# Second-half layer norm and router transposes regrouped into two halves, with unused names and semaphores tidied

A Trainium2 kernel in raw Bass, reviewed for correctness before it was run.

## The reference

~~~python
import numpy as np
import jax
import jax.numpy as jnp
def _softmax(x, axis=-1):
    return jax.nn.softmax(x, axis=axis)
def _gelu(x):
    return jax.nn.gelu(x, approximate=True)
def _silu(x):
    return jax.nn.silu(x)
def _sigmoid(x):
    return jax.nn.sigmoid(x)
def _layernorm(x, axis=-1, eps=1e-05):
    m = jnp.mean(x, axis=axis, keepdims=True)
    v = jnp.var(x, axis=axis, keepdims=True)
    return (x - m) / jnp.sqrt(v + eps)
def _scatter_add(tgt, idx, src, axis=0):
    return tgt.at[idx].add(src)
def _segment_sum(src, seg, n):
    return jax.ops.segment_sum(src, seg, n)
kernel_name = 'mk_xattn_ffn_d1_seqx_r8_5c8827'
def setup_inputs(seed: int=0):
    np.random.seed(seed)
    _w = jnp.asarray
    def _rec_inputs():
        import jax
        import jax.numpy as jnp
        _rk = jax.random.key(seed)
        x = -0.0003929 + 0.9999 * jax.random.normal(jax.random.fold_in(_rk, 1), (1, 1024, 128), jnp.float32)
        _lenS = 1024 - jax.random.randint(jax.random.fold_in(_rk, 7), (1,), 0, max(1, 1024 // 4) + 1, jnp.int32)
        _lenS2 = 6404 - jax.random.randint(jax.random.fold_in(_rk, 8), (1,), 0, max(1, 6404 // 4) + 1, jnp.int32)
        _ctx_1024P = jax.random.normal(jax.random.fold_in(_rk, 11), (1, 16, 128), jnp.float32)
        _ctx_1024c = jax.random.dirichlet(jax.random.fold_in(_rk, 511), 0.3 * jnp.ones((16,), jnp.float32), (1, 6404))
        _ctx_1024t = jnp.einsum('bsk,bkd->bsd', _ctx_1024c, _ctx_1024P)
        _ctx_1024t = _ctx_1024t * jax.lax.rsqrt(jnp.mean(jnp.square(_ctx_1024t)) + 1e-12) * 0.953939
        ctx_1024 = -1.39393e-06 + 0.999914 * (_ctx_1024t + 0.3 * jax.random.normal(jax.random.fold_in(_rk, 611), (1, 6404, 128), jnp.float32))
        return (x, ctx_1024)
    x, ctx_1024 = _rec_inputs()
    def _L0_xattn_setup():
        import jax, jax.numpy as jnp
        import numpy as np
        B, C_LEN, Q_LEN, D = (8, 256, 64, 128)
        key = jax.random.key(seed)
        ks = jax.random.split(key, 10)
        scale = 1.0 / np.sqrt(D)
        return {'c': jax.random.normal(ks[0], (B, C_LEN, D), dtype=jnp.float32), 'q': jax.random.normal(ks[1], (B, Q_LEN, D), dtype=jnp.float32), 'w_cq': jax.random.normal(ks[2], (D,), dtype=jnp.float32) * scale, 'b_cq': jax.random.normal(ks[3], (), dtype=jnp.float32) * scale, 'w_c': jax.random.normal(ks[4], (D,), dtype=jnp.float32) * scale, 'b_c': jax.random.normal(ks[5], (), dtype=jnp.float32) * scale, 'w_q': jax.random.normal(ks[6], (D,), dtype=jnp.float32) * scale, 'b_q': jax.random.normal(ks[7], (), dtype=jnp.float32) * scale, 'W_l': jax.random.normal(ks[8], (D, 4 * D), dtype=jnp.float32) * (1.0 / np.sqrt(4 * D)), 'b_l': jax.random.normal(ks[9], (D,), dtype=jnp.float32) * (1.0 / np.sqrt(4 * D))}
    _L0_xattn_all = _L0_xattn_setup()
    _L0_xattn_in = {k: v for k, v in _L0_xattn_all.items() if k in ('w_cq', 'b_cq', 'w_c', 'b_c', 'w_q', 'b_q', 'W_l', 'b_l')}
    del _L0_xattn_all
    def _L0_ffn_setup():
        import jax, jax.numpy as jnp
        import numpy as np
        B, S, H, F, E = (4, 256, 128, 512, 8)
        key = jax.random.key(seed)
        ks = jax.random.split(key, 8)
        s = 1.0 / np.sqrt(H)
        sf = 1.0 / np.sqrt(F)
        return {'x': jax.random.normal(ks[0], (B, S, H), jnp.float32), 'wr': jax.random.uniform(ks[1], (H, E), jnp.float32, -s, s), 'br': jax.random.uniform(ks[2], (E,), jnp.float32, -s, s), 'w1': jax.random.uniform(ks[3], (E, H, F), jnp.float32, -s, s), 'b1': jax.random.uniform(ks[4], (E, F), jnp.float32, -s, s), 'w2': jax.random.uniform(ks[5], (E, F, H), jnp.float32, -sf, sf), 'b2': jax.random.uniform(ks[6], (E, H), jnp.float32, -sf, sf)}
    _L0_ffn_all = _L0_ffn_setup()
    _L0_ffn_in = {k: v for k, v in _L0_ffn_all.items() if k in ('wr', 'br', 'w1', 'b1', 'w2', 'b2')}
    del _L0_ffn_all
    return {'x': x, 'ctx_1024': ctx_1024, 'L0_xattn_w_cq': _L0_xattn_in['w_cq'], 'L0_xattn_b_cq': _L0_xattn_in['b_cq'], 'L0_xattn_w_c': _L0_xattn_in['w_c'], 'L0_xattn_b_c': _L0_xattn_in['b_c'], 'L0_xattn_w_q': _L0_xattn_in['w_q'], 'L0_xattn_b_q': _L0_xattn_in['b_q'], 'L0_xattn_W_l': _L0_xattn_in['W_l'], 'L0_xattn_b_l': _L0_xattn_in['b_l'], 'L0_ffn_wr': _L0_ffn_in['wr'], 'L0_ffn_br': _L0_ffn_in['br'], 'L0_ffn_w1': _L0_ffn_in['w1'], 'L0_ffn_b1': _L0_ffn_in['b1'], 'L0_ffn_w2': _L0_ffn_in['w2'], 'L0_ffn_b2': _L0_ffn_in['b2']}
def reference(x, ctx_1024, L0_xattn_w_cq, L0_xattn_b_cq, L0_xattn_w_c, L0_xattn_b_c, L0_xattn_w_q, L0_xattn_b_q, L0_xattn_W_l, L0_xattn_b_l, L0_ffn_wr, L0_ffn_br, L0_ffn_w1, L0_ffn_b1, L0_ffn_w2, L0_ffn_b2):
    import jax
    import jax.numpy as jnp
    def _L0_xattn_ref(c, q, w_cq, b_cq, w_c, b_c, w_q, b_q, W_l, b_l):
        import jax, jax.numpy as jnp
        import numpy as np
        B, C_LEN, Q_LEN, D = (8, 256, 64, 128)
        cq = jnp.einsum('bcd,bqd,d->bcq', c, q, w_cq) + b_cq
        s = (c @ w_c + b_c)[:, :, None] + (q @ w_q + b_q)[:, None, :] + cq
        a = jax.nn.softmax(s, axis=2)
        c2q_att = jnp.einsum('bcq,bqd->bcd', a, q)
        b_att = jax.nn.softmax(jnp.max(s, axis=2), axis=1)
        q2c_att = jnp.einsum('bc,bcd->bd', b_att, c)[:, None, :]
        x = jnp.concatenate([c, c2q_att, c * c2q_att, c * q2c_att], axis=-1)
        z = x @ W_l.T + b_l
        return z
    def _L0_ffn_ref(x, wr, br, w1, b1, w2, b2):
        import jax, jax.numpy as jnp
        import numpy as np
        B, S, H, F, E = (4, 256, 128, 512, 8)
        scores = jnp.einsum('bsh,he->bse', x, wr) + br
        expert_id = jnp.argmax(scores, axis=-1)
        h = jnp.einsum('bsh,ehf->ebsf', x, w1) + b1[:, None, None, :]
        h = jax.nn.gelu(h, approximate=False)
        y = jnp.einsum('ebsf,efh->ebsh', h, w2) + b2[:, None, None, :]
        one_hot = jax.nn.one_hot(expert_id, E, dtype=x.dtype)
        out = jnp.einsum('ebsh,bse->bsh', y, one_hot)
        return out
    x = x + _L0_xattn_ref(_layernorm(x, axis=-1), ctx_1024, L0_xattn_w_cq, L0_xattn_b_cq, L0_xattn_w_c, L0_xattn_b_c, L0_xattn_w_q, L0_xattn_b_q, L0_xattn_W_l, L0_xattn_b_l)
    x = x + _L0_ffn_ref(_layernorm(x, axis=-1), L0_ffn_wr, L0_ffn_br, L0_ffn_w1, L0_ffn_b1, L0_ffn_w2, L0_ffn_b2)
    return x
_drawn_inputs = setup_inputs
def setup_inputs(seed=0):
    import zlib
    import numpy as np
    out = dict(_drawn_inputs(seed))
    spreads = {}
    factors = {'L0_ffn_b1': 3.742}
    for name, (base, spread) in spreads.items():
        noise = np.random.default_rng([zlib.crc32(name.encode()), seed]).standard_normal(out[name].shape)
        drawn = base * np.exp(spread * noise) if base else spread * noise
        out[name] = jnp.asarray(drawn.astype(out[name].dtype))
    for name, factor in factors.items():
        out[name] = (out[name] * factor).astype(out[name].dtype)
    return out
~~~

## The kernel before

This version passed the check below.

Parts that the change does not touch are left out, as marked.

~~~python
import concourse.bass as bass
from concourse import mybir
from contextlib import ExitStack
import math
F32 = mybir.dt.float32
F16 = mybir.dt.float16
I32 = mybir.dt.int32
ACT = mybir.ActivationFunctionType
ALU = mybir.AluOpType
AX = mybir.AxisListType
P = 128
def build(nc, x, ctxT, ctx, w_cq, w_c, w_q, b3, wlT, b_l, wr, br, w1, b1, w2, b2, out):
    N, D = x.shape
    Q = ctx.shape[0]
    E, _, F = w1.shape
    T = N // P
    QT = -(-Q // P)
    QF = Q // P
    QTAIL = Q - QF * P
    QP = QT * P
    FC = F // P
    CH = 512
    NCH = -(-Q // CH)
    GR = 2 * CH
    NG = -(-Q // GR)
    TW = GR // P
    TAILP = QP - (NG - 1) * GR
    GS = 16.0
    LIFT = 14 * math.log(2.0)
    EPS = 1e-5
    WC = E * F // (T // 2)
    NB = T + E - 1
    ROUTE_CONSTS = 17
    ROW = 2 * D + 1
    NOWHERE = 1 << 20
    RING = 3
    XRE = E * F + (F + D) + (F + D) // 2
    LAG = 4
    def cols(k, size):
        return k * size, min((k + 1) * size, Q)
    def tiles(e):
        return range(e * TW, min((e + 1) * TW, QT))
    es = ExitStack()
    with es:
        def sb(name, shape, dt=F32):
            return es.enter_context(nc.sbuf_tensor(name, shape, dt))
        def sem(name):
            return es.enter_context(nc.semaphore(name))
# ... lines 49 to 58 left out
        S = sb("S", [P, Q])
# ... lines 60 to 62 left out
        PT = sb("PT", [P, 2 * QT, P], F16)
# ... lines 64 to 115 left out
        def carve(n, dt=F32):
            at[0] += n
            return S[:, at[0] - n:at[0]].bitcast(dt) if dt != F32 else S[:, at[0] - n:at[0]]
        xblk = carve(RING * D).rearrange("p (r d) -> p r d", d=D)
        rest = carve(NB * (D + 1)).rearrange("p (b w) -> p b w", w=D + 1)
        hf = carve(RING * F).rearrange("p (r f) -> p r f", f=F)
        more = carve(E * T).rearrange("p (a b) -> p a b", b=T)
        rank = carve(T * E).rearrange("p (a b) -> p a b", b=E)
        rsc = carve(T * E).rearrange("p (a b) -> p a b", b=E)
        cand = carve(T * E).rearrange("p (a b) -> p a b", b=E)
        past = carve(NB * E).rearrange("p (a b) -> p a b", b=E)
        oneh = carve(T * E // 2, F16).rearrange("p (a b) -> p a b", b=E)
        nblk, sblk, eblk = carve(E), carve(E), carve(E)
        posf, rmx, bexpf = carve(T), carve(T), carve(NB)
        pos, bexp = carve(T, I32), carve(NB, I32)
        Pc = Phl[:, :, :, :].rearrange("p r a w -> p (r a w)")
        hp = Pc[:, 0:RING * 2 * F].rearrange("p (r a f) -> p r a f", r=RING, a=2)
        xTp = Pc[:, RING * 2 * F:RING * 2 * F + RING * 2 * P].rearrange("p (r a w) -> p r a w", r=RING, a=2)
        x2n = pay[:, :, 0:D]
        x1 = pay[:, :, D:2 * D]
        x2T = Pf[:, 0, 0:N]
        yf = stageT[:, 0:RING * D].rearrange("p (r d) -> p r d", d=D)
        yt = stageT[:, RING * D:2 * RING * D].rearrange("p (r d) -> p r d", d=D)
        x_sb = Pf[:, 0, :].rearrange("p (t d) -> p t d", d=D)
        b12f = stageT[0:40, E * F:E * F + F + D]
        b12t = stageT[0:40, E * F + F + D:E * F + F + D + (F + D) // 2].bitcast(F16)
        psS = [es.enter_context(nc.psum_tensor(f"psS{i}", [P, GR], F32)) for i in range(3)]
        psX = es.enter_context(nc.psum_tensor("psX", [P, CH], F32))
        psO = es.enter_context(nc.psum_tensor("psO", [P, CH], F32))
        psA = [psO, psX]
        x_landed = sem("x_landed")
        x_re_landed = sem("x_re_landed")
        x_re_ready = sem("x_re_ready")
        small_landed = sem("small_landed")
        qT_landed = [sem(f"qT_landed{n}") for n in range(NG)]
        qn_landed = [sem(f"qn_landed{n}") for n in range(NG)]
        qtail_landed = sem("qtail_landed")
        late_landed = sem("late_landed")
        w_landed = [sem(f"w_landed{k}") for k in range(T)]
        out_landed = sem("out_landed")
        consts_ready = sem("consts_ready")
        tail_zeroed = sem("tail_zeroed")
        var_ready = sem("var_ready")
        sqrt_ready = sem("sqrt_ready")
        rstd_ready = sem("rstd_ready")
        x2n_pool_ready = sem("x2n_pool_ready")
        c_ready = sem("c_ready")
        cT_in_psum = sem("cT_in_psum")
        g_ready = sem("g_ready")
        vecs16_ready = sem("vecs16_ready")
        cT_ready = sem("cT_ready")
        late_g_ready = sem("late_g_ready")
        late_gh_ready = sem("late_gh_ready")
        late_gl_ready = sem("late_gl_ready")
        qTh_ready = sem("qTh_ready")
# ... lines 171 to 230 left out
        xs = nc.dram_tensor("rows_by_expert", [NB * P, ROW], F32).ap()
        block = es.enter_context(nc.Block())
        psH = [psS[i][:, 0:CH] for i in range(RING)]
        psY = [psS[i][:, CH:CH + 2 * D] for i in range(RING)]
        psXT = [psX, psO, psX]
        H = T // 2
        GROUPS = ((0, H), (H, T - 1), (T - 1, T))
        TURNS = ((0, H), (H, T - 2), (T - 2, T - 1), (T - 1, T))
        aT_psum = [psS[2][:, 0:CH], psS[2][:, CH:GR], psS[2][:, CH:GR], psO[:, 0:P]]
        z_psum = [psS[0][:, 0:CH], psS[1][:, 0:CH], psO[:, P:P + D]]
        x2T_psum = [psS[2][:, 0:CH], psS[2][:, CH:GR], psX[:, 0:P]]
        cT_psum = [psO, psX]
        router_psum = psS[0][:, CH:CH + T * E]
        rank_psum, count_psum = psS[0][:, 0:T * E], psS[1][:, 0:E]
        POOL_LOW = (0, 2, 5)
        DVE_LOW = [n for n in range(NG) if n not in POOL_LOW]
        def ctx_rows(n):
            j0, j1 = n * 8, min(n * 8 + 8, QT)
            return stageN[:, j0 * D:j1 * D].rearrange("p (j d) -> p j d", d=D), j0, j1
        LOW_POOL = (3,)
        LOW_DVE = [e for e in range(NG) if e not in LOW_POOL]
        def wait_low(eng, t, e):
            if isinstance(t, int) and t == T - 1:
                eng.wait_ge(low_done, t * len(LOW_DVE) + e + 1)
            elif e in LOW_POOL:
                eng.wait_ge(low_pool_done, t * len(LOW_POOL) + LOW_POOL.index(e) + 1)
            else:
                eng.wait_ge(low_done, t * len(LOW_DVE) + LOW_DVE.index(e) + 1)
        def piece(e):
# ... lines 260 to 264 left out
        def _(sp):
# ... lines 266 to 293 left out
            def transpose(t, e, has_prev):
# ... lines 295 to 299 left out
                src, _, _, dst = piece(e)
                sp.dma_start_transpose(dst, src).then_inc(pT_landed[e], 16)
            for t in range(T):
                for e in range(NG):
# ... lines 304 to 313 left out
            for i in range(RING):
                sp.dma_start(xblk[:, i, :], xs[i * P:(i + 1) * P, 0:D]).then_inc(x_blk_landed[i], 16)
            sp.dma_start(rest[:, :, :],
                         xs.rearrange("(b p) w -> p b w", p=P)[:, :, D:ROW]).then_inc(rest_landed, 16)
            with sp.Fori(0, NB // RING - 1) as k:
                for i in range(RING):
                    sp.wait_ge(xT_in_psum, k * RING + i + 1)
                    sp.dma_start(xblk[:, i, :],
                                 xs[bass.ds((k * RING + RING + i) * P, P), 0:D]).then_inc(x_blk_landed[i], 16)
        NSMALL = 6
        NLATE = 2
        @block.gpsimd
        def _(pool):
            nc.gpsimd.memset(idf[:, :], 0.0).then_inc(consts_ready, 1)
            nc.gpsimd.memset(ones[:, :], 1.0).then_inc(consts_ready, 1)
            pool.wait_ge(consts_ready, 2)
            nc.gpsimd.affine_select(out=idf[:, :], in_=idf[:, :], compare_op=ALU.not_equal, fill=1.0, base=0,
                                    pattern=[[-1, P]], channel_multiplier=1).then_inc(consts_ready, 1)
            nc.gpsimd.memset(stageN[:, QF * D:QT * D], 0.0).then_inc(tail_zeroed, 1)
            nc.gpsimd.memset(Ptail[:, :, :], 0.0).then_inc(consts_ready, 1)
            for n in POOL_LOW:
                a, b = cols(n, GR)
                pool.wait_ge(qTh_ready, n + 1)
                nc.gpsimd.tensor_tensor(qTl[:, a:b], stageT[:, a:b], qTh[:, a:b],
                                        ALU.subtract).then_inc(qTl_pool_ready, 1)
            for n in range(NG):
                pool.wait_ge(qnh_ready, n + 1)
                src, j0, j1 = ctx_rows(n)
                nc.gpsimd.tensor_tensor(qn[:, j0:j1, 1, :], src, qn[:, j0:j1, 0, :],
                                        ALU.subtract).then_inc(qn_ready, 1)
            pool.wait_ge(late_gh_ready, 1)
            nc.gpsimd.tensor_tensor(gl[:, CH:N], g32[:, CH:N], gh[:, CH:N], ALU.subtract).then_inc(late_gl_ready, 1)
            step = [0]
            def then(ins):
                step[0] += 1
                ins.then_inc(route_consts, 1)
                pool.wait_ge(route_consts, step[0])
            def numbers(dst, n, pattern, base=0):
                then(nc.gpsimd.iota(ints[:, 0:n], pattern=pattern, base=base, channel_multiplier=0))
                then(nc.gpsimd.tensor_copy(dst, ints[:, 0:n]))
# ... lines 354 to 363 left out
            def low_piece(t, e):
                pool.wait_ge(high_done, t * NG + e + 1)
                _, hi, lo, _ = piece(e)
                nc.gpsimd.tensor_tensor(lo, Pf[:, e % 3, 0:hi.shape[1]], hi, ALU.subtract).then_inc(low_pool_done, 1)
            for e in LOW_POOL:
                low_piece(0, e)
            pool.wait_ge(b12_landed, 64)
            then(nc.gpsimd.memset(b12[:, :], 0.0))
            then(nc.gpsimd.tensor_copy(b12[0:E, :], b12f[0:E, :]))
            then(nc.gpsimd.tensor_copy(b12t[32:32 + E, :], b12f[32:32 + E, :]))
            nc.gpsimd.tensor_tensor(b12[32:32 + E, :], b12f[32:32 + E, :], b12t[32:32 + E, :],
                                    ALU.subtract).then_inc(b12_ready, 1)
            pool.wait_ge(b12_ready, 1)
            nc.gpsimd.memset(empty[:, :], 0.0).then_inc(empty_ready, 1)
            pool.wait_ge(empty_ready, 1)
            nc.gpsimd.iota(empty[:, 2 * D:ROW].bitcast(I32), pattern=[[0, 1]], base=NOWHERE,
                           channel_multiplier=0).then_inc(empty_ready, 1)
# ... lines 381 to 384 left out
            def split(n):
                parts, at = (w1p, n * WC) if n < H else (w2p, (n - H) * WC)
                src = stageT[:, at:at + WC]
                pool.wait_ge(w_landed[n], 16)
                nc.gpsimd.tensor_copy(parts[:, 0, at:at + WC], src).then_inc(w_high, 1)
                pool.wait_ge(w_high, n + 1)
                nc.gpsimd.tensor_tensor(parts[:, 1, at:at + WC], src, parts[:, 0, at:at + WC],
                                        ALU.subtract).then_inc(w_low, 1)
            for e in LOW_POOL:
                low_piece(1, e)
            pool.wait_ge(x_re_landed, 16)
            pool.wait_ge(small_landed, 16 * NSMALL)
            nc.gpsimd.tensor_tensor(x_re, x_re, blr[:, :].unsqueeze(1).broadcast_to([P, T, D]),
                                    ALU.add).then_inc(x_re_ready, 1)
            split(0)
            for t in range(2, T - 1):
                for e in LOW_POOL:
                    low_piece(t, e)
                split(t - 1)
            split(T - 2)
            split(T - 1)
            pool.wait_ge(rstd_ready, 3)
            for t in range(H, T - 1):
                nc.gpsimd.tensor_scalar(x2n[:, t, :], x1[:, t, :], mv[:, t, 0:1], rstd[:, t:t + 1],
                                        ALU.subtract, ALU.mult).then_inc(x2n_pool_ready, 1)
            pool.wait_ge(x2n_pool_ready, T - 1 - H)
            pool.wait_ge(x2n_ready, H + 1)
            nc.gpsimd.tensor_copy(pay[:, :, 2 * D:ROW].bitcast(I32), token[:, :].unsqueeze(2)).then_inc(tokens_ready, 1)
            pool.wait_ge(tokens_ready, 1)
            pool.wait_ge(slots_emptied, 16 * (NB // RING))
            pool.wait_ge(pos_ready, 1)
            for t in range(T):
                pool.indirect_dma_start(out=xs, out_offset=bass.IndirectOffsetOnAxis(ap=pos[:, t:t + 1], axis=0),
                                        in_=pay[:, t, :], in_offset=None).then_inc(rows_sent, 16)
            for b in range(NB):
                i = b % RING
                pool.wait_ge(y_ready, b + 1)
                pool.indirect_dma_start(out=out, out_offset=bass.IndirectOffsetOnAxis(ap=ids[:, i:i + 1], axis=0),
                                        in_=yf[:, i, :], in_offset=None, bounds_check=N - 1,
                                        oob_is_err=False).then_inc(y_landed[i], 16)
            for i in range(RING):
                pool.wait_ge(y_landed[i], 16 * (NB // RING))
        @block.scalar
        def _(act):
# ... lines 429 to 433 left out
            act.dma_start(wrs[:, :], wr).then_inc(late_landed, 16)
            def deviation(n, t0, t1):
                act.wait_ge(var_ready, n)
                nc.scalar.activation(sc1[:, t0:t1], sc2[:, t0:t1], ACT.Sqrt).then_inc(sqrt_ready, 1)
            deviation(1, 0, T)
            for n in range(NG):
# ... lines 440 to 442 left out
            for n in range(NG):
# ... lines 444 to 446 left out
                src, j0, j1 = ctx_rows(n)
                nc.scalar.copy(qn[:, j0:j1, 0, :], src).then_inc(qnh_ready, 1)
            act.wait_ge(cT_in_psum, 2)
            act.wait_ge(g_ready, 2)
            for h in range(2):
                nc.scalar.copy(cT[:, h * CH:(h + 1) * CH], cT_psum[h][:, :]).then_inc(cT_ready, 1)
            act.wait_ge(vecs16_ready, 1)
            nc.scalar.activation(g32[:, CH:N], cT_psum[1][:, :], ACT.Identity, bias=vecs16[:, 1:2],
                                 scale=vecs16[:, 0:1]).then_inc(late_g_ready, 1)
            act.wait_ge(late_g_ready, 1)
            nc.scalar.copy(gh[:, CH:N], g32[:, CH:N]).then_inc(late_gh_ready, 1)
            def exp_piece(t, e):
                a, b = cols(e, GR)
# ... lines 460 to 487 left out
                exp_piece(T - 1, e)
                high(T - 1, e, True)
                if e == 2:
                    act.wait_ge(nM_ready, 1)
                    nc.scalar.activation(eb[:, :], Mrow[:, :], ACT.Exp, bias=nM[:, :],
                                         accum_out=es1[:, :]).then_inc(eb_ready, 1)
            act.wait_ge(eb_ready, 1)
            nc.scalar.activation(warm[:, 0:1], es1[:, :], ACT.Sqrt)
            deviation(2, 0, H)
            deviation(3, H, T - 1)
            deviation(4, T - 1, T)
            nc.scalar.activation(warm[:, 1:2], es1[:, :], ACT.Gelu)
            def x_high(b, i):
                act.wait_ge(xT_in_psum, b + 1)
                if not isinstance(b, int) or b >= RING:
                    act.wait_ge(h_in_psum, b - RING + 1)
                nc.scalar.copy(xTp[:, i, 0, :], psXT[i][:, 0:P]).then_inc(xT_high, 1)
            def hidden(b, i):
                act.wait_ge(h_in_psum, b + 1)
                if not isinstance(b, int) or b >= RING:
# ... lines 508 to 510 left out
                act.wait_ge(gelu_done, b + 1)
                nc.scalar.copy(hp[:, i, 0, :], hf[:, i, :]).then_inc(h_high, 1)
            for i in range(RING):
                x_high(i, i)
# ... lines 515 to 522 left out
        def _(dve):
            chain = [0]
            def link(ins):
                chain[0] += 1
                ins.then_inc(dve_chain, 1)
                dve.wait_ge(dve_chain, chain[0])
            norms = [0]
            def statistics(src, t0, t1):
                for t in range(t0, t1):
                    last = nc.vector.bn_stats(out=st[:, t, :], in_=src[:, t, :])
                link(last)
                for t in range(t0, t1):
                    last = nc.vector.bn_aggr(out=mv[:, t, :], in_=st[:, t, :])
                link(last)
            def inverse_deviation(t0, t1):
                r = slice(t0, t1)
                nc.vector.tensor_scalar(sc2[:, r], mv[:, r, 1], EPS, None, ALU.add).then_inc(var_ready, 1)
                norms[0] += 1
                dve.wait_ge(sqrt_ready, norms[0])
                link(nc.vector.reciprocal(rstd[:, r], sc1[:, r]))
                link(nc.vector.tensor_tensor(sc1[:, r], rstd[:, r], rstd[:, r], ALU.mult))
                link(nc.vector.tensor_tensor(sc1[:, r], sc1[:, r], sc2[:, r], ALU.mult))
                link(nc.vector.tensor_scalar(sc1[:, r], sc1[:, r], -0.5, 1.5, ALU.mult, ALU.add))
                nc.vector.tensor_tensor(rstd[:, r], rstd[:, r], sc1[:, r], ALU.mult).then_inc(rstd_ready, 1)
                dve.wait_ge(rstd_ready, norms[0])
            def normalise(src, dst, t0, t1, done):
                inverse_deviation(t0, t1)
                for t in range(t0, t1):
                    nc.vector.tensor_scalar(dst[:, t, :], src[:, t, :], mv[:, t, 0:1], rstd[:, t:t + 1],
                                            ALU.subtract, ALU.mult).then_inc(done, 1)
            dve.wait_ge(x_landed, 16)
            statistics(x_sb, 0, T)
            normalise(x_sb, c_sb, 0, T, c_ready)
            dve.wait_ge(small_landed, 16 * NSMALL)
            nc.vector.tensor_scalar(vecs16[:, :], vecs[:, 0:2], GS, None, ALU.mult).then_inc(vecs16_ready, 1)
            dve.wait_ge(vecs16_ready, 1)
            nc.vector.tensor_copy(b3r[:, :], b3s[:, :].broadcast_to([3, T])).then_inc(g_ready, 1)
            dve.wait_ge(cT_in_psum, 1)
            link(nc.vector.tensor_scalar(g32[:, 0:CH], cT_psum[0][:, :], vecs16[:, 0:1], vecs16[:, 1:2],
                                         ALU.mult, ALU.add))
            link(nc.vector.tensor_copy(gh[:, 0:CH], g32[:, 0:CH]))
            nc.vector.tensor_tensor(gl[:, 0:CH], g32[:, 0:CH], gh[:, 0:CH], ALU.subtract).then_inc(g_ready, 1)
            def low_qT(n):
                a, b = cols(n, GR)
                dve.wait_ge(qTh_ready, n + 1)
                nc.vector.tensor_tensor(qTl[:, a:b], stageT[:, a:b], qTh[:, a:b],
                                        ALU.subtract).then_inc(qTl_ready, 1)
            def scores(u, n, has_prev):
                a, b = cols(n, GR)
# ... lines 572 to 579 left out
            def row_max(u):
# ... lines 581 to 584 left out
                nc.vector.tensor_scalar(negb[:, bass.ds(u, 1)], mx[:, bass.ds(u, 1)], -1.0, LIFT,
                                        ALU.mult, ALU.add).then_inc(negb_ready, 1)
            def low(t, e):
                if e in LOW_POOL and not (isinstance(t, int) and t == T - 1):
                    return
                dve.wait_ge(high_done, t * NG + e + 1)
                _, hi, lo, _ = piece(e)
                nc.vector.tensor_tensor(lo, Pf[:, e % 3, 0:hi.shape[1]], hi, ALU.subtract).then_inc(low_done, 1)
            def attended(t, odd):
                nc.vector.tensor_reduce(out=Ls[:, :], in_=Lp[:, bass.ds(t * NG, NG)], axis=AX.X,
# ... lines 595 to 598 left out
                dve.wait_ge(pv_done, (t + 1) * NG)
                nc.vector.tensor_scalar(otmp[:, :], psA[odd][:, 0:D], Li[:, :], None, ALU.mult).then_inc(o_small, 1)
                dve.wait_ge(o_small, 3 * t + 3)
                nc.vector.scalar_tensor_tensor(out=a_sb[:, bass.ts(t, D)], in0=psA[odd][:, D:2 * D], scalar=Li[:, :],
                                               in1=otmp[:, :], op0=ALU.mult, op1=ALU.add).then_inc(o_out, 1)
            def step(t, odd, has_prev, has_next):
                for e in range(NG):
# ... lines 606 to 620 left out
            dve.wait_ge(row_term_in_psum, 1)
            nc.vector.tensor_copy(row_term[:, :], psX[:, 0:T]).then_inc(row_term_ready, 1)
            with dve.Fori(1, T - 2, 2) as t:
                step(t, 1, True, True)
                step(t + 1, 0, True, True)
            def transposed(g):
                t0, t1 = TURNS[g]
                a, b = t0 * P, t1 * P
                dve.wait_ge(scores_in_psum, T * NG)
                dve.wait_ge(aT_in_psum, g + 1)
                link(nc.vector.tensor_copy(aT[:, a:b], aT_psum[g][:, 0:b - a]))
                nc.vector.tensor_tensor(caT[:, a:b], aT[:, a:b], cT[:, a:b], ALU.mult).then_inc(caT_ready, 1)
            def residual(g):
                dve.wait_ge(x_re_ready, 1)
                t0, t1 = GROUPS[g]
                dve.wait_ge(z_in_psum, g + 1)
                dve.wait_ge(scores_in_psum, T * NG)
                link(nc.vector.tensor_tensor(x1[:, t0:t1, :],
                                             z_psum[g][:, 0:(t1 - t0) * D].rearrange("p (t d) -> p t d", d=D),
                                             x_re[:, t0:t1, :], ALU.add))
            def router_operand(g):
                a, b = GROUPS[g][0] * P, GROUPS[g][1] * P
                dve.wait_ge(x2T_in_psum, g + 1)
                nc.vector.tensor_copy(x2T[:, a:b], x2T_psum[g][:, 0:b - a]).then_inc(x2T_ready, 1)
            dve.wait_ge(max_parts, T)
            dve.wait_ge(row_term_ready, 1)
            link(nc.vector.tensor_tensor(Mrow[:, :], mx[:, :], row_term[:, :], ALU.add))
            nc.vector.tensor_reduce(out=m1[:, :], in_=Mrow[:, :], axis=AX.X, op=ALU.max).then_inc(m1_ready, 1)
            low(T - 1, 0)
            dve.wait_ge(m1T_in_psum, 1)
            nc.vector.tensor_reduce(out=m2[:, :], in_=psS[1][0:1, 0:P], axis=AX.X, op=ALU.max).then_inc(m2_ready, 1)
            transposed(0)
            low(T - 1, 1)
            dve.wait_ge(top_in_psum, 1)
            nc.vector.tensor_scalar(nM[:, :], psS[0][:, CH:CH + 1], -1.0, None, ALU.mult).then_inc(nM_ready, 1)
            transposed(1)
            low(T - 1, 2)
# ... lines 658 to 660 left out
            dve.wait_ge(q2c_in_psum, 1)
            link(nc.vector.reciprocal(Bi[:, :], psS[1][:, CH:CH + 1]))
            link(nc.vector.tensor_tensor(q2c[:, :], psS[0][:, CH:CH + 1], Bi[:, :], ALU.mult))
            dve.wait_ge(late_landed, 16 * NLATE)
            nc.vector.scalar_tensor_tensor(out=wc2[:, :], in0=wl[:, 3, :], scalar=q2c[:, :], in1=wl[:, 0, :],
                                           op0=ALU.mult, op1=ALU.add).then_inc(wc2_ready, 1)
            low(T - 1, 5)
            transposed(2)
            low(T - 1, 6)
            residual(0)
            statistics(x1, 0, H)
            normalise(x1, x2n, 0, H, x2n_ready)
            residual(1)
            statistics(x1, H, T - 1)
            attended(T - 1, 1)
            transposed(3)
            inverse_deviation(H, T - 1)
            residual(2)
            statistics(x1, T - 1, T)
            router_operand(0)
            normalise(x1, x2n, T - 1, T, x2n_ready)
            router_operand(1)
            router_operand(2)
            dve.wait_ge(router_in_psum, 1)
            link(nc.vector.tensor_tensor(rsc[:, :, :], router_psum.rearrange("p (t e) -> p t e", e=E),
                                         brs[:, :].unsqueeze(1).broadcast_to([P, T, E]), ALU.add))
            link(nc.vector.tensor_reduce(out=rmx[:, :], in_=rsc[:, :, :], axis=AX.X, op=ALU.max))
            link(nc.vector.tensor_tensor(cand[:, :, :], rsc[:, :, :],
                                         rmx[:, :].unsqueeze(2).broadcast_to([P, T, E]), ALU.is_lt))
            dve.wait_ge(route_consts, ROUTE_CONSTS)
            iob = iota_e[:, :].unsqueeze(1).broadcast_to([P, T, E])
            link(nc.vector.scalar_tensor_tensor(out=cand[:, :, :], in0=cand[:, :, :], scalar=float(E), in1=iob,
                                                op0=ALU.mult, op1=ALU.add))
            link(nc.vector.tensor_reduce(out=rmx[:, :], in_=cand[:, :, :], axis=AX.X, op=ALU.min))
            nc.vector.tensor_tensor(oneh[:, :, :], iob, rmx[:, :].unsqueeze(2).broadcast_to([P, T, E]),
                                    ALU.is_equal).then_inc(chosen_ready, 1)
            dve.wait_ge(ranks_in_psum, 1)
            link(nc.vector.tensor_tensor(more[:, :, :], count_psum.unsqueeze(2).broadcast_to([P, E, T]),
                                         kedge[:, :, :], ALU.is_gt))
            link(nc.vector.tensor_reduce(out=nblk[:, :], in_=more[:, :, :], axis=AX.X, op=ALU.add))
            link(nc.vector.tensor_tensor(more[:, :, :], tri[:, :, :],
                                         nblk[:, :].unsqueeze(1).broadcast_to([P, E, E]), ALU.mult))
            link(nc.vector.tensor_reduce(out=sblk[:, :], in_=more[:, :, :], axis=AX.X, op=ALU.add))
# ... lines 704 to 714 left out
            def x_low(b, i):
                dve.wait_ge(xT_high, b + 1)
                nc.vector.tensor_tensor(xTp[:, i, 1, :], psXT[i][:, 0:P], xTp[:, i, 0, :],
                                        ALU.subtract).then_inc(xT_low, 1)
            def hidden_low(b, i):
                dve.wait_ge(h_high, b + 1)
                nc.vector.tensor_tensor(hp[:, i, 1, :], hf[:, i, :], hp[:, i, 0, :], ALU.subtract).then_inc(h_low, 1)
            def finish(b, i):
                dve.wait_ge(y_in_psum, b + 1)
# ... lines 724 to 748 left out
        def _(pe):
            pe.wait_ge(consts_ready, 3)
            for t in range(T):
                pe.wait_ge(c_ready, t + 1)
                last = nc.tensor.transpose(cT_psum[t // 4][:, (t % 4) * P:(t % 4 + 1) * P], c_sb[:, t, :], idf[:, :])
                if t % 4 == 3:
                    last.then_inc(cT_in_psum, 1)
            def scores(u, c, has_prev):
                a, b = cols(c, CH)
# ... lines 758 to 768 left out
                if c % 2 == 1 or c == NCH - 1:
                    last.then_inc(scores_in_psum, 1)
            def weighted(t, odd, e, has_prev):
                pe.wait_ge(pT_landed[e], 16 * (t + 1))
# ... lines 773 to 777 left out
                for i, j in enumerate(tiles(e)):
# ... lines 779 to 781 left out
                    last = nc.tensor.matmul(psA[odd][:, 0:D], PT[:, 2 * e * TW + n + i, :], qn[:, j, 0, :],
                                            start=False, stop=(j == QT - 1), skip_group_check=True)
                last.then_inc(pv_done, 1)
            def row_terms():
                pe.wait_ge(cT_ready, 2)
                pe.wait_ge(late_g_ready, 1)
                nc.tensor.matmul(psX[:, 0:T], ones[0:3, :], b3r[:, :], start=True, stop=False, skip_group_check=True)
                for t in range(T):
                    last = nc.tensor.matmul(psX[:, t:t + 1], cT[:, t * P:(t + 1) * P], vecs[:, 2:3],
                                            start=False, stop=(t == T - 1), skip_group_check=True)
                last.then_inc(row_term_in_psum, 1)
            def step(t, odd, has_prev, has_next):
                for e in range(NG):
# ... lines 795 to 817 left out
            def turn_a(g):
                t0, t1 = TURNS[g]
                pe.wait_ge(o_out, t1)
                if g == 2:
                    pe.wait_ge(caT_ready, 2)
                for t in range(t0, t1):
                    last = nc.tensor.transpose(aT_psum[g][:, (t - t0) * P:(t - t0 + 1) * P],
                                               a_sb[:, t * D:(t + 1) * D], idf[:, :])
                last.then_inc(aT_in_psum, 1)
            def linear_a(g):
                t0, t1 = TURNS[g]
                pe.wait_ge(caT_ready, g + 1)
                if g < 2:
                    pe.wait_ge(nM_ready, 1)
                pe.wait_ge(late_landed, 16 * NLATE)
                for t in range(t0, t1):
                    k = t // H if t < T - 1 else 2
                    dst = z_psum[k][:, (t - GROUPS[k][0]) * D:(t - GROUPS[k][0] + 1) * D]
                    r = slice(t * P, (t + 1) * P)
                    nc.tensor.matmul(dst, aT[:, r], wl[:, 1, :], start=(t == GROUPS[k][0]), stop=False,
                                     skip_group_check=True)
                    nc.tensor.matmul(dst, caT[:, r], wl[:, 2, :], start=False, stop=False, skip_group_check=True)
            def linear_c(g):
                t0, t1 = GROUPS[g]
                pe.wait_ge(wc2_ready, 1)
                for t in range(t0, t1):
                    last = nc.tensor.matmul(z_psum[g][:, (t - t0) * D:(t - t0 + 1) * D], cT[:, t * P:(t + 1) * P],
                                            wc2[:, :], start=False, stop=(t == t1 - 1), skip_group_check=True)
                last.then_inc(z_in_psum, 1)
            def turn_x2(g):
                t0, t1 = GROUPS[g]
                if g == 1:
                    pe.wait_ge(x2n_pool_ready, t1 - t0)
                else:
                    pe.wait_ge(x2n_ready, H if g == 0 else H + 1)
                for t in range(t0, t1):
                    last = nc.tensor.transpose(x2T_psum[g][:, (t - t0) * P:(t - t0 + 1) * P], x2n[:, t, :], idf[:, :])
                last.then_inc(x2T_in_psum, 1)
            def router(g):
                t0, t1 = GROUPS[g]
                pe.wait_ge(x2T_ready, g + 1)
                for t in range(t0, t1):
                    last = nc.tensor.matmul(router_psum[:, t * E:(t + 1) * E], x2T[:, t * P:(t + 1) * P], wrs[:, :],
                                            start=True, stop=True)
                if g == 2:
                    last.then_inc(router_in_psum, 1)
            pe.wait_ge(scores_out, T * NG)
            turn_a(0)
            turn_a(1)
            pe.wait_ge(m1_ready, 1)
            nc.tensor.transpose(psS[1][0:1, 0:P], m1[:, :], idf[:, :]).then_inc(m1T_in_psum, 1)
            weighted(T - 2, 0, 3, True)
            pe.wait_ge(m2_ready, 1)
            nc.tensor.matmul(psS[0][:, CH:CH + 1], ones[0:1, :], m2[:, :], start=True, stop=True)\
                .then_inc(top_in_psum, 1)
            weighted(T - 2, 0, 4, True)
# ... lines 874 to 878 left out
            for t in range(T):
                nc.tensor.matmul(psS[0][:, CH:CH + 1], c_sb[:, t, :], eb[:, t:t + 1], start=(t == 0), stop=(t == T - 1))
            nc.tensor.matmul(psS[1][:, CH:CH + 1], ones[:, :], es1[:, :], start=True, stop=True)\
                .then_inc(q2c_in_psum, 1)
            weighted(T - 1, 1, 0, True)
# ... lines 884 to 887 left out
            weighted(T - 1, 1, 3, True)
            linear_a(2)
            linear_c(1)
            for e in (4, 5, 6):
                weighted(T - 1, 1, e, True)
            turn_x2(0)
            turn_a(3)
            linear_a(3)
            linear_c(2)
            turn_x2(1)
            router(0)
            turn_x2(2)
            router(1)
            router(2)
            pe.wait_ge(chosen_ready, 1)
            nc.tensor.matmul(rank_psum, before[:, :], oneh[:, :, :].rearrange("p t e -> p (t e)"),
                             start=True, stop=False, skip_group_check=True)
            for t in range(T - 1):
                nc.tensor.matmul(rank_psum[:, (t + 1) * E:T * E], ones16[:, :],
                                 oneh[:, t, :].unsqueeze(1).broadcast_to([P, T - 1 - t, E]),
                                 start=False, stop=(t == T - 2), skip_group_check=True)
            for t in range(T):
                last = nc.tensor.matmul(count_psum, ones16[:, :], oneh[:, t, :], start=(t == 0), stop=(t == T - 1))
            last.then_inc(ranks_in_psum, 1)
            def turn(lap, i):
                pe.wait_ge(x_blk_landed[i], 16 * (lap + 1))
                b = lap * RING + i
                ago = (1, 3, 2)[i]
                if not isinstance(b, int) or b >= ago:
                    pe.wait_ge(xT_low, b - ago + 1)
                nc.tensor.transpose(psXT[i][:, 0:P], xblk[:, i, :], idf[:, :]).then_inc(xT_in_psum, 1)
            expert_reg = [pe.alloc_register(f"expert{j}") for j in range(RING + 2)]
            def experts(b, n):
                pe.reg_load(expert_reg[0:n], bexp[0:1, bass.ds(b, n)])
                return [pe.snap(r, min_val=0, max_val=E - 1) for r in expert_reg[0:n]]
            def up(b, i, e, fresh):
# ... lines 924 to 927 left out
                for f in range(FC):
# ... lines 929 to 933 left out
                    last = nc.tensor.matmul(dst, b12[:, f * P:(f + 1) * P],
                                            pick[:, bass.ds(e, 1), :].rearrange("p o w -> p (o w)"),
                                            start=False, stop=True)
                last.then_inc(h_in_psum, 1)
            def down(b, i, e, fresh):
                pe.wait_ge(h_low, b + 1)
# ... lines 940 to 973 left out
def kernel(**inputs):
# ... lines 975 to 998 left out
    args = [nc.dram_tensor(k, v.shape, _mybir.dt.from_np(v.dtype), kind="ExternalInput").ap()
            for k, v in arrays.items()]
    args.append(nc.dram_tensor("out_x", arrays["in_x"].shape, _mybir.dt.float32, kind="ExternalOutput").ap())
# ... lines 1002 to 1005 left out
~~~

## The change

The second layer norm and the router operand are handled in two halves of four row tiles instead of groups of four, three and one. VectorE normalises all of rows H to T in one pass, so GpSimd no longer computes three tiles of `x2n`, and `rstd_ready` and `x2n_pool_ready` go away. TensorE turns each half into one PSUM bank of `psS[2]`, and the first half's router matmuls run while the last row tile is still being finished. Constants are gathered at the top, `Pc` gets a clearer name and `out_landed` is dropped.

~~~diff
--- before.py
+++ after.py
@@ -30,8 +30,9 @@
     EPS = 1e-5
     WC = E * F // (T // 2)
     NB = T + E - 1
     ROUTE_CONSTS = 17
+    NSMALL, NLATE = 6, 2
     ROW = 2 * D + 1
     NOWHERE = 1 << 20
     RING = 3
     XRE = E * F + (F + D) + (F + D) // 2
@@ -127,11 +128,11 @@
         oneh = carve(T * E // 2, F16).rearrange("p (a b) -> p a b", b=E)
         nblk, sblk, eblk = carve(E), carve(E), carve(E)
         posf, rmx, bexpf = carve(T), carve(T), carve(NB)
         pos, bexp = carve(T, I32), carve(NB, I32)
-        Pc = Phl[:, :, :, :].rearrange("p r a w -> p (r a w)")
-        hp = Pc[:, 0:RING * 2 * F].rearrange("p (r a f) -> p r a f", r=RING, a=2)
-        xTp = Pc[:, RING * 2 * F:RING * 2 * F + RING * 2 * P].rearrange("p (r a w) -> p r a w", r=RING, a=2)
+        parts_ring = Phl[:, :, :, :].rearrange("p r a w -> p (r a w)")
+        hp = parts_ring[:, 0:RING * 2 * F].rearrange("p (r a f) -> p r a f", r=RING, a=2)
+        xTp = parts_ring[:, RING * 2 * F:RING * 2 * F + RING * 2 * P].rearrange("p (r a w) -> p r a w", r=RING, a=2)
         x2n = pay[:, :, 0:D]
         x1 = pay[:, :, D:2 * D]
         x2T = Pf[:, 0, 0:N]
         yf = stageT[:, 0:RING * D].rearrange("p (r d) -> p r d", d=D)
@@ -151,15 +152,12 @@
         qn_landed = [sem(f"qn_landed{n}") for n in range(NG)]
         qtail_landed = sem("qtail_landed")
         late_landed = sem("late_landed")
         w_landed = [sem(f"w_landed{k}") for k in range(T)]
-        out_landed = sem("out_landed")
         consts_ready = sem("consts_ready")
         tail_zeroed = sem("tail_zeroed")
         var_ready = sem("var_ready")
         sqrt_ready = sem("sqrt_ready")
-        rstd_ready = sem("rstd_ready")
-        x2n_pool_ready = sem("x2n_pool_ready")
         c_ready = sem("c_ready")
         cT_in_psum = sem("cT_in_psum")
         g_ready = sem("g_ready")
         vecs16_ready = sem("vecs16_ready")
@@ -237,9 +235,9 @@
         GROUPS = ((0, H), (H, T - 1), (T - 1, T))
         TURNS = ((0, H), (H, T - 2), (T - 2, T - 1), (T - 1, T))
         aT_psum = [psS[2][:, 0:CH], psS[2][:, CH:GR], psS[2][:, CH:GR], psO[:, 0:P]]
         z_psum = [psS[0][:, 0:CH], psS[1][:, 0:CH], psO[:, P:P + D]]
-        x2T_psum = [psS[2][:, 0:CH], psS[2][:, CH:GR], psX[:, 0:P]]
+        x2T_psum = [psS[2][:, 0:CH], psS[2][:, CH:GR]]
         cT_psum = [psO, psX]
         router_psum = psS[0][:, CH:CH + T * E]
         rank_psum, count_psum = psS[0][:, 0:T * E], psS[1][:, 0:E]
         POOL_LOW = (0, 2, 5)
@@ -319,10 +317,8 @@
                 for i in range(RING):
                     sp.wait_ge(xT_in_psum, k * RING + i + 1)
                     sp.dma_start(xblk[:, i, :],
                                  xs[bass.ds((k * RING + RING + i) * P, P), 0:D]).then_inc(x_blk_landed[i], 16)
-        NSMALL = 6
-        NLATE = 2
         @block.gpsimd
         def _(pool):
             nc.gpsimd.memset(idf[:, :], 0.0).then_inc(consts_ready, 1)
             nc.gpsimd.memset(ones[:, :], 1.0).then_inc(consts_ready, 1)
@@ -402,14 +398,9 @@
                     low_piece(t, e)
                 split(t - 1)
             split(T - 2)
             split(T - 1)
-            pool.wait_ge(rstd_ready, 3)
-            for t in range(H, T - 1):
-                nc.gpsimd.tensor_scalar(x2n[:, t, :], x1[:, t, :], mv[:, t, 0:1], rstd[:, t:t + 1],
-                                        ALU.subtract, ALU.mult).then_inc(x2n_pool_ready, 1)
-            pool.wait_ge(x2n_pool_ready, T - 1 - H)
-            pool.wait_ge(x2n_ready, H + 1)
+            pool.wait_ge(x2n_ready, T)
             nc.gpsimd.tensor_copy(pay[:, :, 2 * D:ROW].bitcast(I32), token[:, :].unsqueeze(2)).then_inc(tokens_ready, 1)
             pool.wait_ge(tokens_ready, 1)
             pool.wait_ge(slots_emptied, 16 * (NB // RING))
             pool.wait_ge(pos_ready, 1)
@@ -493,10 +484,9 @@
                                          accum_out=es1[:, :]).then_inc(eb_ready, 1)
             act.wait_ge(eb_ready, 1)
             nc.scalar.activation(warm[:, 0:1], es1[:, :], ACT.Sqrt)
             deviation(2, 0, H)
-            deviation(3, H, T - 1)
-            deviation(4, T - 1, T)
+            deviation(3, H, T)
             nc.scalar.activation(warm[:, 1:2], es1[:, :], ACT.Gelu)
             def x_high(b, i):
                 act.wait_ge(xT_in_psum, b + 1)
                 if not isinstance(b, int) or b >= RING:
@@ -533,21 +523,18 @@
                 link(last)
                 for t in range(t0, t1):
                     last = nc.vector.bn_aggr(out=mv[:, t, :], in_=st[:, t, :])
                 link(last)
-            def inverse_deviation(t0, t1):
+            def normalise(src, dst, t0, t1, done):
                 r = slice(t0, t1)
                 nc.vector.tensor_scalar(sc2[:, r], mv[:, r, 1], EPS, None, ALU.add).then_inc(var_ready, 1)
                 norms[0] += 1
                 dve.wait_ge(sqrt_ready, norms[0])
                 link(nc.vector.reciprocal(rstd[:, r], sc1[:, r]))
                 link(nc.vector.tensor_tensor(sc1[:, r], rstd[:, r], rstd[:, r], ALU.mult))
                 link(nc.vector.tensor_tensor(sc1[:, r], sc1[:, r], sc2[:, r], ALU.mult))
                 link(nc.vector.tensor_scalar(sc1[:, r], sc1[:, r], -0.5, 1.5, ALU.mult, ALU.add))
-                nc.vector.tensor_tensor(rstd[:, r], rstd[:, r], sc1[:, r], ALU.mult).then_inc(rstd_ready, 1)
-                dve.wait_ge(rstd_ready, norms[0])
-            def normalise(src, dst, t0, t1, done):
-                inverse_deviation(t0, t1)
+                link(nc.vector.tensor_tensor(rstd[:, r], rstd[:, r], sc1[:, r], ALU.mult))
                 for t in range(t0, t1):
                     nc.vector.tensor_scalar(dst[:, t, :], src[:, t, :], mv[:, t, 0:1], rstd[:, t:t + 1],
                                             ALU.subtract, ALU.mult).then_inc(done, 1)
             dve.wait_ge(x_landed, 16)
@@ -637,12 +624,11 @@
                 dve.wait_ge(scores_in_psum, T * NG)
                 link(nc.vector.tensor_tensor(x1[:, t0:t1, :],
                                              z_psum[g][:, 0:(t1 - t0) * D].rearrange("p (t d) -> p t d", d=D),
                                              x_re[:, t0:t1, :], ALU.add))
-            def router_operand(g):
-                a, b = GROUPS[g][0] * P, GROUPS[g][1] * P
-                dve.wait_ge(x2T_in_psum, g + 1)
-                nc.vector.tensor_copy(x2T[:, a:b], x2T_psum[g][:, 0:b - a]).then_inc(x2T_ready, 1)
+            def router_operand(h):
+                dve.wait_ge(x2T_in_psum, h + 1)
+                nc.vector.tensor_copy(x2T[:, h * H * P:(h + 1) * H * P], x2T_psum[h][:, :]).then_inc(x2T_ready, 1)
             dve.wait_ge(max_parts, T)
             dve.wait_ge(row_term_ready, 1)
             link(nc.vector.tensor_tensor(Mrow[:, :], mx[:, :], row_term[:, :], ALU.add))
             nc.vector.tensor_reduce(out=m1[:, :], in_=Mrow[:, :], axis=AX.X, op=ALU.max).then_inc(m1_ready, 1)
@@ -673,15 +659,13 @@
             residual(1)
             statistics(x1, H, T - 1)
             attended(T - 1, 1)
             transposed(3)
-            inverse_deviation(H, T - 1)
+            router_operand(0)
             residual(2)
             statistics(x1, T - 1, T)
-            router_operand(0)
-            normalise(x1, x2n, T - 1, T, x2n_ready)
+            normalise(x1, x2n, H, T, x2n_ready)
             router_operand(1)
-            router_operand(2)
             dve.wait_ge(router_in_psum, 1)
             link(nc.vector.tensor_tensor(rsc[:, :, :], router_psum.rearrange("p (t e) -> p t e", e=E),
                                          brs[:, :].unsqueeze(1).broadcast_to([P, T, E]), ALU.add))
             link(nc.vector.tensor_reduce(out=rmx[:, :], in_=rsc[:, :, :], axis=AX.X, op=ALU.max))
@@ -843,24 +827,20 @@
                 for t in range(t0, t1):
                     last = nc.tensor.matmul(z_psum[g][:, (t - t0) * D:(t - t0 + 1) * D], cT[:, t * P:(t + 1) * P],
                                             wc2[:, :], start=False, stop=(t == t1 - 1), skip_group_check=True)
                 last.then_inc(z_in_psum, 1)
-            def turn_x2(g):
-                t0, t1 = GROUPS[g]
-                if g == 1:
-                    pe.wait_ge(x2n_pool_ready, t1 - t0)
-                else:
-                    pe.wait_ge(x2n_ready, H if g == 0 else H + 1)
-                for t in range(t0, t1):
-                    last = nc.tensor.transpose(x2T_psum[g][:, (t - t0) * P:(t - t0 + 1) * P], x2n[:, t, :], idf[:, :])
+            def turn_x2(h):
+                pe.wait_ge(x2n_ready, (h + 1) * H)
+                for t in range(h * H, (h + 1) * H):
+                    last = nc.tensor.transpose(x2T_psum[h][:, (t - h * H) * P:(t - h * H + 1) * P], x2n[:, t, :],
+                                               idf[:, :])
                 last.then_inc(x2T_in_psum, 1)
-            def router(g):
-                t0, t1 = GROUPS[g]
-                pe.wait_ge(x2T_ready, g + 1)
-                for t in range(t0, t1):
+            def router(h):
+                pe.wait_ge(x2T_ready, h + 1)
+                for t in range(h * H, (h + 1) * H):
                     last = nc.tensor.matmul(router_psum[:, t * E:(t + 1) * E], x2T[:, t * P:(t + 1) * P], wrs[:, :],
                                             start=True, stop=True)
-                if g == 2:
+                if h == 1:
                     last.then_inc(router_in_psum, 1)
             pe.wait_ge(scores_out, T * NG)
             turn_a(0)
             turn_a(1)
@@ -893,13 +873,11 @@
             turn_x2(0)
             turn_a(3)
             linear_a(3)
             linear_c(2)
+            router(0)
             turn_x2(1)
-            router(0)
-            turn_x2(2)
             router(1)
-            router(2)
             pe.wait_ge(chosen_ready, 1)
             nc.tensor.matmul(rank_psum, before[:, :], oneh[:, :, :].rearrange("p t e -> p (t e)"),
                              start=True, stop=False, skip_group_check=True)
             for t in range(T - 1):
~~~

## The check

The check is the build for the chip, then a run in the instruction-level simulator with its race detector on. The run must end, and the outputs must be finite and agree with the reference within bounds. The ways it can end:

A. it passes
B. a data race: two accesses to the same memory (SBUF, PSUM or DRAM) that nothing orders, a PSUM bank conflict among them
C. a semaphore race: a wait that different increments can meet, or an increment or clear that is not ordered with a wait and can change what the wait sees
D. deadlock or hang: instructions wait on each other for ever, whether the build finds the cycle, the simulator stops, or the run times out
E. NaN or inf turns up in an output or on the way
F. wrong values: finite, but they differ from the reference by more than the check allows
G. a read of memory that was never written or still holds another tile's data, or an access out of bounds
H. the build refuses the kernel: no space, an operand or instruction that the hardware rules do not allow, or a check of the builder such as low-precision accumulation
I. the chip stops the program with an error

## The review, before the run

Sizes: T = 8, H = 4, P = 128, CH = 512, NG = 7. Each half of `x2n` is four 128-column transposes, exactly one 512-column bank.

**Semaphore counts.**
- `var_ready` and `sqrt_ready`: `normalise` runs three times (0..T, 0..H, H..T). ACT has `deviation(1, 0, T)`, `deviation(2, 0, H)` and `deviation(3, H, T)`, so the counts match at three.
- `x2n_ready`: 4 + 4 = 8 increments, all by VectorE. `turn_x2` waits for 4 and 8; Pool waits for `T` = 8.
- `x2T_in_psum` and `x2T_ready`: two increments each, waited at 1 and 2. `router_in_psum` is raised at `h == 1`.
- `dve_chain`: the new `link` on the last `rstd` product sits outside every `Fori`, so the Python counter stays true.

**Deadlock.**
- The PE tail is `turn_x2(0)`, `turn_a(3)`, `linear_a(3)`, `linear_c(2)`, `router(0)`, `turn_x2(1)`, `router(1)`.
- The VectorE tail is `attended`, `transposed(3)`, `router_operand(0)`, `residual(2)`, `statistics`, `normalise(H, T)`, `router_operand(1)`.
- `transposed(3)` needs `turn_a(3)`, and `router_operand(0)` needs `turn_x2(0)`, which is earlier on PE. `residual(2)` needs `linear_c(2)`, which PE reaches before it waits in `router(0)`.
- `router(0)` needs only `x2T_ready` 1, which VectorE raises before `residual(2)`. `turn_x2(1)` then needs the eight norms, and ACT's third deviation depends only on VectorE. There is no cycle.

**PSUM.**
- `x2T_psum[0]` reuses `aT_psum[0]`, and `x2T_psum[1]` reuses `aT_psum[1]` and `aT_psum[2]`. The copies in `transposed(0..2)` are linked on VectorE before the `x2n_ready` increments PE waits for.
- While PE writes the second bank of `psS[2]`, VectorE has finished reading the first: `router_operand(0)` precedes the second `normalise`.
- `router_psum` is the second bank of `psS[0]`. Its earlier users (`nM`, `q2c`) were read before `wc2_ready`. While `router(0)` writes it, VectorE can be reading `z_psum[2]` in `psO`, a different bank.
- Each router matmul is its own start/stop group. A later start clears flags, not data, as the Trainium skill's PSUM page states, so the first half's scores survive `router(1)`.
- `psX` no longer holds a turned tile. Its last reader before the expert phase is `attended`, ordered by `turn_a(3)` waiting on `o_out`.

**SBUF reuse.**
- `x2T` is `Pf[:, 0, 0:N]`, now written earlier. The last users of that slot are exp piece 6 of the last tile, its high copy and `low(T - 1, 6)`. The low part goes through the SP transpose, `pT_landed[6]` and `weighted(T - 1, 1, 6)`. That runs before `turn_x2(0)`, whose `x2T_in_psum` gates the write. The move is safe.
- `mv` for H..T comes from two `statistics` calls, both ending in `link`, before `normalise` reads it.
- `sc1[:, H:T]` is written by ACT only after `var_ready` 3. The first norm's VectorE uses were linked.
- `rstd` is linked before it is used as a pointer scalar.
- `pay`: Pool's indirect DMAs read `x2n`, `x1` and the token column. `pool.wait_ge(x2n_ready, T)` covers the first two, since `x1` was linked earlier. `tokens_ready` covers the third.

**Shapes and numerics.** `x2T_psum[h][:, :]` and the `x2T` slice are both [128, 512] fp32. The norm formula is unchanged; three tiles move from Pool to VectorE with the same subtract and multiply. No dtype changes.

**Names.** No visible line still uses `inverse_deviation`, `rstd_ready`, `x2n_pool_ready`, `out_landed` or `Pc`. `NSMALL, NLATE` are now bound before every block.

The least trusted place is the unseen code: a leftover use of a removed name would stop the build. After that comes the earlier `router_operand(0)` write into `Pf`, closed above.

Chances: A 93, B 2, C 1, D 1, E 0.3, F 1, G 0.5, H 1, I 0.2.

Forecast: A.

## The result

The version passed the check.

## Why

The change removes a helper engine from the second norm and cuts the number of handshakes. It holds because each removed wait has a replacement or guarded work that has left GpSimd, and because the two instruction tails still interleave. T is 8 and H is 4.

**Counts of the norm.** `normalise` raises `var_ready` three times, and ACT answers with `deviation(1, 0, T)`, `deviation(2, 0, H)` and `deviation(3, H, T)`. The third range matches `normalise(x1, x2n, H, T, x2n_ready)`. Had `deviation(3, H, T - 1)` stayed alone, column 7 of `sc1` would still hold the first norm's correction factor, and the last tile would be scaled wrongly. Had `deviation(4, T - 1, T)` stayed, ACT would wait for a fourth `var_ready` that nobody raises. Neither slip was run.

**The pointer scalar.** `rstd` was guarded by `dve.wait_ge(rstd_ready, norms[0])`. Now it is `link(nc.vector.tensor_tensor(rstd[:, r], rstd[:, r], sc1[:, r], ALU.mult))`, which also increments a semaphore and waits for it. Dropping the wait without this link would leave `rstd[:, t:t + 1]` read straight after its write. The Trainium skill's VectorE page reports such reads as stale on trn2. `link` counts in Python, and these calls are outside every `Fori`, so its count stays exact.

**The tile count.** All eight `x2n_ready` increments come from VectorE in order. `turn_x2` waits for `(h + 1) * H`, which is 4 and then 8, and Pool waits for `T`.

**The order of the two tails.** On PE the code order is `turn_x2(0)`, `turn_a(3)`, `linear_a(3)`, `linear_c(2)`, `router(0)`, `turn_x2(1)`, `router(1)`. On VectorE it is `transposed(3)`, `router_operand(0)`, `residual(2)`, `statistics`, `normalise`, `router_operand(1)`. Each VectorE wait on PE in this tail is met by a PE step that comes before the next PE wait on a later VectorE step; the wait on `sqrt_ready` inside `normalise` is met by ACT.

A small move would have broken this. Suppose `router(0)` stood before `turn_a(3)` on PE, while `transposed(3)` stands before `router_operand(0)` on VectorE. Then `router(0)` would wait for `x2T_ready` from `router_operand(0)`, and `transposed(3)` would wait for `aT_in_psum` from `turn_a(3)`. That is a deadlock. It was not run.

**PSUM.** Four turned tiles fill one 512-column bank. The second half's bank held `aT_psum[1]` and `aT_psum[2]`. Their VectorE copies are linked in `transposed(1)` and `transposed(2)`, ahead of any second-norm `x2n_ready`. `router(0)` writes the second bank of `psS[0]` while `residual(2)` reads `psO`, a different bank.

**The early write to `x2T`.** `Pf` slot 0 was last used by piece 6 of the last tile. `low(T - 1, 6)` waits on `high_done`, so ACT is finished, and its own read precedes `router_operand(0)` on the same engine with linked steps between. PE reads columns 0 to 511 in `router(0)`, while `router_operand(1)` later writes 512 to 1023.

**The payload.** Pool's token copy and the scatter DMAs follow `pool.wait_ge(x2n_ready, T)`. `x1` is linked before the norm that raises those increments.

**What is not settled.** The pass covers this build and the run the check made. A leftover use of a removed name in left-out lines that the build executes is ruled out by the pass, not by reading. Whether the regrouping saves or costs time is not shown.

## On a chip

A chip's table-driven `Sqrt` and `Gelu` are left open: the Trainium skill's ScalarE page gives a measured error of up to 58 ULP for sqrt on inputs in [1, 2). By the code, one Newton step refines `rstd` and the expert is then picked by an exact comparison with the row maximum, so a near tie could choose another expert. How often that would happen is not shown.

## The review in hindsight

The forecast of A was right. The deciding step was writing out the PE tail and the VectorE tail side by side and matching each wait to an earlier step on the other engine. Together with the three-against-three count of `var_ready` and `sqrt_ready` and the eight `x2n_ready` increments, that closed the likely ways for such a regrouping to deadlock or miscount.

One argument was longer than needed. For the reuse of `Pf` slot 0 the review went through the SP transpose, `pT_landed[6]` and `weighted(T - 1, 1, 6)`. The low part's wait on `high_done` and the linked VectorE steps between its read and `router_operand(0)` already settle it. The write was also gated by the first `x2T_in_psum` increment both before and after the change.

Its least trusted place was a removed name surviving in lines left out. Reading could not close that, and a one per cent chance for H was a fair price.

## What to carry to other kernels

When work moves from a helper engine back to the main one, list each semaphore that disappears and name the wait that now covers the same write, including same-engine reads through pointer scalars. Then recount the increments on every engine that answers the loop, with the column ranges beside them. When steps are reordered on two engines, write both orders out in full and check that no wait on one side needs a step that stands behind a wait on the other which, directly or through a third engine, needs a step after the first wait.
